# A change to a kernel

A Trainium2 kernel in Tile for eight cores. Each change is traced through the code before it is run; then its result is given, and at the end why.

## The inputs

From the reference program:

~~~python
kernel_name = 'mk_conv_seq_d1_conv_nchw512_r2_6f6ea7'
_drawn_inputs = setup_float32
def setup_float32(seed: int=0):
    np.random.seed(seed)
    _w = jnp.asarray
    def _rec_inputs():
        import jax
        import jax.numpy as jnp
        _gk = jax.random.key(0)
        x = 7.22e-05 + 1 * jax.random.normal(jax.random.fold_in(_gk, 1), (4, 256, 32, 32), jnp.float32)
        return x
    x = _rec_inputs()
    def _L0_conv_setup():
        import jax, jax.numpy as jnp
        import numpy as np
        N_HEADS = 4
        N_GROUPS = 32
        EPS = 1e-05
        def _group_norm(x, w, b):
            bsz, c, h, wd = x.shape
            xg = x.reshape(bsz, N_GROUPS, c // N_GROUPS, h, wd)
            mean = xg.mean(axis=(2, 3, 4), keepdims=True)
            var = xg.var(axis=(2, 3, 4), keepdims=True)
            xg = (xg - mean) * jax.lax.rsqrt(var + EPS)
            x = xg.reshape(bsz, c, h, wd)
            return x * w[None, :, None, None] + b[None, :, None, None]
        def _conv1x1(x, w, b):
            return jnp.einsum('bchw,oc->bohw', x, w) + b[None, :, None, None]
        key = jax.random.key(0)
        ks = jax.random.split(key, 6)
        c = 256
        x = jax.random.normal(ks[0], (4, c, 32, 32), dtype=jnp.float32)
        s = 1.0 / np.sqrt(c)
        wq = jax.random.normal(ks[1], (c, c), dtype=jnp.float32) * s
        wk = jax.random.normal(ks[2], (c, c), dtype=jnp.float32) * s
        wv = jax.random.normal(ks[3], (c, c), dtype=jnp.float32) * s
        wp = jax.random.normal(ks[4], (c, c), dtype=jnp.float32) * s
        zeros = jnp.zeros((c,), dtype=jnp.float32)
        return {'x': x, 'gn_w': jnp.ones((c,), dtype=jnp.float32), 'gn_b': zeros, 'wq': wq, 'bq': zeros, 'wk': wk, 'bk': zeros, 'wv': wv, 'bv': zeros, 'wp': wp, 'bp': zeros}
    _L0_conv_all = _L0_conv_setup()
    _L0_conv_in = {k: v for k, v in _L0_conv_all.items() if k in ('gn_w', 'gn_b', 'wq', 'bq', 'wk', 'bk', 'wv', 'bv', 'wp', 'bp')}
    del _L0_conv_all
    return {'x': x, 'L0_conv_gn_w': _L0_conv_in['gn_w'], 'L0_conv_gn_b': _L0_conv_in['gn_b'], 'L0_conv_wq': _L0_conv_in['wq'], 'L0_conv_bq': _L0_conv_in['bq'], 'L0_conv_wk': _L0_conv_in['wk'], 'L0_conv_bk': _L0_conv_in['bk'], 'L0_conv_wv': _L0_conv_in['wv'], 'L0_conv_bv': _L0_conv_in['bv'], 'L0_conv_wp': _L0_conv_in['wp'], 'L0_conv_bp': _L0_conv_in['bp']}
def setup_float32(seed=0):
    import zlib
    import numpy as np
    out = dict(_drawn_inputs(seed))
    spreads = {'L0_conv_gn_w': (1.0, 0.2),
     'L0_conv_gn_b': (0.0, 0.1),
     'L0_conv_bq': (0.0, 0.8),
     'L0_conv_bk': (0.0, 0.8),
     'L0_conv_bv': (0.0, 0.1),
     'L0_conv_bp': (0.0, 0.1)}
    factors = {}
    for name, (base, spread) in spreads.items():
        noise = np.random.default_rng([zlib.crc32(name.encode()), seed]).standard_normal(out[name].shape)
        drawn = base * np.exp(spread * noise) if base else spread * noise
        out[name] = jnp.asarray(drawn.astype(out[name].dtype))
    for name, factor in factors.items():
        out[name] = (out[name] * factor).astype(out[name].dtype)
    return out
def setup_inputs():
    return {k: jnp.asarray(v).astype(jnp.bfloat16) for k, v in setup_float32(0).items()}
~~~

## The kernel

This version passes the check below.

~~~python
import concourse.bass as bass
import concourse.mybir as mybir
from concourse.libnrt import PhysicalAddress, get_dma_mask_from_physical, logical_to_physical_core_id
BF = mybir.dt.bfloat16
F32 = mybir.dt.float32
AF = mybir.ActivationFunctionType
ALU = mybir.AluOpType
ET = mybir.EngineType
C = 256
T = 1024
NB = 4
EPS = 1e-5
def input_shard_spec():
    return {
        "x": (("core_a", "core_b"), None, None, None),
        "L0_conv_wq": ("hbm", None),
        "L0_conv_wk": ("hbm", None),
        "L0_conv_wv": ("hbm", None),
        "L0_conv_bq": ("hbm",),
        "L0_conv_bk": ("hbm",),
        "L0_conv_bv": ("hbm",),
    }
def kernel(tc, ins, outs):
    nc = tc.nc
    x = ins["x"][:, :, :, :].rearrange("b (ct p) h w -> (b ct) p (h w)", p=128)
    out_v = outs[0][:, :, :, :].rearrange("b (ct p) h w -> p (b ct) (h w)", p=128)
    from contextlib import ExitStack
    with ExitStack() as st:
        cp = st.enter_context(tc.tile_pool(name="cp", bufs=1))
        pp = st.enter_context(tc.tile_pool(name="pp", bufs=4))
        sp = st.enter_context(tc.tile_pool(name="spsum", bufs=3, space=bass.MemoryType.PSUM))
        mp = st.enter_context(tc.tile_pool(name="mpsum", bufs=2, space=bass.MemoryType.PSUM))
        pieces = [(i, 0, 2) for i in range(NB - 1)] + [(NB - 1, 0, 1), (NB - 1, 1, 2)]
        recv = [cp.tile([128, 4, c1 - c0, 256], BF, name=f"recv{i}_{c0}") for i, c0, c1 in pieces]
        arecv = cp.tile([128, NB, 128], BF, name="arecv")
        cc = st.enter_context(
            tc.collective(replica_groups=[list(range(8))], shared_outs=[arecv[:]] + [r[:] for r in recv], sems=2 + NB)
        )
        st.enter_context(tc.manual_schedule(engines={ET.PE, ET.Activation, ET.DVE}))
        mine = nc.tensor.partition_id() % 2
        theirs = 1 - mine
        xt = cp.tile([128, 2, T], BF, name="xt")
        vrow = cp.tile([6, 128], BF, name="vrow")
        vrow2 = cp.tile([3, 128], BF, name="vrow2")
        wn = {n: cp.tile([128, C], BF, name=n + "_n") for n in ("wq", "wk", "wv")}
        wpn = cp.tile([128, 2, C], BF, name="wp_n")
        def ld_x(eng, ct, hh):
            eng.dma_start(out=xt[:, ct, hh * 512 : hh * 512 + 512], in_=x[ct][:, hh * 512 : hh * 512 + 512])
        def ld_w(eng, n):
            eng.dma_start(out=wn[n][:], in_=ins["L0_conv_" + n][:, :])
        def ld_v(eng, n, r, k):
            eng.dma_start(out=vrow[r : r + k, :], in_=ins["L0_conv_" + n][:].rearrange("(k p) -> k p", p=128))
        def ld_v2(eng, n, r, k):
            eng.dma_start(out=vrow2[r : r + k, :], in_=ins["L0_conv_" + n][:].rearrange("(k p) -> k p", p=128))
        nc.scalar.preload_act_table(AF.Sqrt)
        ld_x(nc.sync, 0, 0)
        ld_x(nc.scalar, 0, 1)
        ld_x(nc.sync, 1, 0)
        ld_x(nc.scalar, 1, 1)
        ld_w(nc.sync, "wk")
        ld_w(nc.sync, "wq")
        ld_w(nc.sync, "wv")
        ld_v(nc.sync, "bq", 4, 1)
        ld_v(nc.sync, "bk", 5, 1)
        nc.sync.dma_start(out=wpn[:], in_=ins["L0_conv_wp"][:, :].rearrange("(ot p) c -> p ot c", p=128))
        warm = cp.tile([128, 512], BF, name="warm")
        ident = cp.tile([128, 128], BF, name="ident")
        nc.vector.memset(ident[:], 1.0)
        gmat = cp.tile([128, 128], F32, name="gmat")
        nc.vector.memset(gmat[:], 0.125)
        nc.vector.memset(warm[:], 0.0)
        epsc = cp.tile([128, 1], F32, name="epsc")
        nc.vector.memset(epsc[:], EPS)
        nc.gpsimd.affine_select(out=ident[:], in_=ident[:], compare_op=ALU.is_equal, fill=0.0, base=0, pattern=[[-1, 128]], channel_multiplier=1)
        g3 = gmat[:].rearrange("p (g e) -> p g e", e=8)
        nc.gpsimd.affine_select(out=g3, in_=g3, compare_op=ALU.is_ge, fill=0.0, base=0, pattern=[[-8, 16], [0, 8]], channel_multiplier=1)
        nc.gpsimd.affine_select(out=g3, in_=g3, compare_op=ALU.is_ge, fill=0.0, base=7, pattern=[[8, 16], [0, 8]], channel_multiplier=-1)
        ld_v(nc.gpsimd, "gn_w", 0, 2)
        ld_v(nc.gpsimd, "gn_b", 2, 2)
        ld_v2(nc.gpsimd, "bv", 0, 1)
        ld_v2(nc.gpsimd, "bp", 1, 2)
        v_sb = cp.tile([128, 8, 2, 65], BF, name="v_sb")
        nc.gpsimd.memset(v_sb[:, :, :, 64:65], 1.0)
        wps = mp.tile([128, 512], F32, name="m")
        def spin(n, cols, off=0):
            for _ in range(n):
                nc.tensor.matmul(wps[:, 0:cols], lhsT=warm[:, 0:128], rhs=warm[:, 0:cols], start=True, stop=True)
        for off in (mine, theirs):
            nc.tensor.matmul(wps[:, 0:128], lhsT=warm[:, 0:128], rhs=warm[:, bass.ds(off * 128, 128)], start=True, stop=True)
        spin(5, 512)
        st6 = cp.tile([128, 3, 6], F32, name="st6")
        mv = cp.tile([128, 2, 2], F32, name="mv")
        s2 = cp.tile([128, 2], F32, name="s2")
        sm = cp.tile([128, 2, 2], F32, name="sm")
        junk = cp.tile([128, 2, 512], BF, name="junk")
        def second_moment(out, ct):
            nc.vector.scalar_tensor_tensor(out=out, in0=mv[:, ct, 0:1], scalar=mv[:, ct, 0:1], in1=mv[:, ct, 1:2], op0=ALU.mult, op1=ALU.add)
        nc.vector.bn_stats(out=st6[:, 0, :], in_=xt[:, 0, 0:512])
        nc.vector.bn_aggr(out=mv[:, 0, :], in_=st6[:, 0, :])
        nc.scalar.activation(junk[:, 0, :], xt[:, 0, 512:1024], AF.Copy, scale=1.0 / 1024, accum_out=s2[:, 0:1])
        nc.scalar.activation(junk[:, 1, :], xt[:, 0, 512:1024], AF.Square, scale=1024.0**-0.5, accum_out=s2[:, 1:2])
        nc.vector.bn_stats(out=st6[:, 1, :], in_=xt[:, 1, 0:512])
        nc.vector.bn_stats(out=st6[:, 2, :], in_=xt[:, 1, 512:1024])
        second_moment(mv[:, 0, 1:2], 0)
        nc.vector.bn_aggr(out=mv[:, 1, :], in_=st6[:, 1:3, :].rearrange("p a b -> p (a b)"))
        nc.vector.scalar_tensor_tensor(out=sm[:, 0, :], in0=mv[:, 0, :], scalar=0.5, in1=s2[:], op0=ALU.mult, op1=ALU.add)
        second_moment(sm[:, 1, 1:2], 1)
        nc.vector.tensor_copy(sm[:, 1, 0:1], mv[:, 1, 0:1])
        gps = mp.tile([128, 2, 2], F32, name="m")
        wT = sp.tile([128, 2, 3, 128], BF, name="s")
        for w, n in enumerate(("wk", "wq", "wv")):
            for ct in range(2):
                nc.tensor.transpose(wT[:, ct, w, :], wn[n][:, ct * 128 : ct * 128 + 128], ident[:])
        spin(1, 256)
        nc.tensor.matmul(gps[:].rearrange("p a b -> p (a b)"), lhsT=gmat[:], rhs=sm[:].rearrange("p a b -> p (a b)"), start=True, stop=True)
        vps = sp.tile([128, 6], BF, name="s")
        nc.tensor.transpose(vps[:], vrow[:], ident[0:6, 0:6])
        wr = cp.tile([128, 2, 3, 128], BF, name="wr")
        wt = cp.tile([128, 2, 3, 128], BF, name="wt")
        nvar = cp.tile([128, 2], F32, name="nvar")
        std = cp.tile([128, 2], F32, name="std")
        rstd = cp.tile([128, 2], F32, name="rstd")
        xn = cp.tile([128, 2, T], BF, name="xn")
        vcol = cp.tile([128, 6], F32, name="vcol")
        vcol2 = cp.tile([128, 3], F32, name="vcol2")
        gbb = cp.tile([128, 2], BF, name="gbb")
        def centre(ct, hh):
            sl = slice(hh * 512, hh * 512 + 512)
            nc.vector.tensor_scalar(out=xn[:, ct, sl], in0=xt[:, ct, sl], scalar1=gps[:, ct, 0:1], scalar2=None, op0=ALU.subtract)
        for ct in range(2):
            nc.vector.tensor_scalar(out=nvar[:, ct : ct + 1], in0=gps[:, ct, 0:1], scalar1=gps[:, ct, 0:1], scalar2=gps[:, ct, 1:2], op0=ALU.mult, op1=ALU.subtract)
        nc.scalar.copy(wr[:], wT[:])
        nc.scalar.activation(std[:], nvar[:], AF.Sqrt, scale=-1.0, bias=epsc[:])
        nc.scalar.copy(vcol[:], vps[:])
        nc.scalar.copy(gbb[:], vps[:, 2:4])
        nc.scalar.preload_act_table(AF.Exp)
        centre(0, 0)
        centre(1, 0)
        nc.vector.reciprocal(rstd[:], std[:])
        def scale_w(eng, ct, lo, hi):
            eng.tensor_scalar(out=wt[:, ct, lo:hi, :], in0=wr[:, ct, lo:hi, :], scalar1=rstd[:, ct : ct + 1], scalar2=vcol[:, ct : ct + 1], op0=ALU.mult, op1=ALU.mult)
        scale_w(nc.vector, 0, 0, 2)
        scale_w(nc.vector, 1, 0, 2)
        spin(20, 128)
        bps = mp.tile([128, 3], F32, name="m")
        for k, w in enumerate((1, 0, 2)):
            for ct in range(2):
                nc.tensor.matmul(bps[:, k : k + 1], lhsT=wr[:, ct, w, :], rhs=gbb[:, ct : ct + 1], start=(k == 0 and ct == 0), stop=(k == 2 and ct == 1), skip_group_check=True)
        bias = cp.tile([128, 3], F32, name="bias")
        nc.vector.tensor_tensor(out=bias[:, 0:2], in0=bps[:, 0:2], in1=vcol[:, 4:6], op=ALU.add)
        centre(0, 1)
        centre(1, 1)
        for ct in range(2):
            scale_w(nc.gpsimd, ct, 2, 3)
        k_sb = cp.tile([128, T], BF, name="k_sb")
        q_sb = cp.tile([128, 8, 128], BF, name="q_sb")
        def mm_k(ps, hh):
            for ct in range(2):
                nc.tensor.matmul(ps, lhsT=wt[:, ct, 0, :], rhs=xn[:, ct, hh * 512 : hh * 512 + 512], start=(ct == 0), stop=(ct == 1))
        def mm_q(ps, i0, n, which):
            for ct in range(2):
                xv = xn[:, ct, :].rearrange("p (i r) -> p i r", r=256)
                nc.tensor.matmul(ps, lhsT=wt[:, ct, 1, :], rhs=xv[:, i0 : i0 + n, bass.ds(which * 128, 128)], start=(ct == 0), stop=(ct == 1))
        def ev_q(ps, b0, n):
            nc.vector.tensor_scalar(out=q_sb[:, b0 : b0 + n, :], in0=ps, scalar1=bias[:, 0:1], scalar2=None, op0=ALU.add)
        def mm_v(ps, t0):
            for t in range(4):
                for ct in range(2):
                    nc.tensor.matmul(ps[:, t, :], lhsT=xn[:, ct, (t0 + t) * 128 : (t0 + t) * 128 + 128], rhs=wt[:, ct, 2, :], start=(ct == 0), stop=(ct == 1))
        def ev_v(ps, t0):
            nc.vector.tensor_copy(v_sb[:, t0 : t0 + 4, :, 0:64], ps[:].rearrange("p t (h d) -> p t h d", d=64))
        s_t = {}
        e_t = {}
        av_t = {}
        def mm_s(n):
            b, g = n // 2, n % 2
            s = s_t[n] = sp.tile([128, 2, 4, 128], F32, name="s")
            for t4 in range(4):
                t = 4 * g + t4
                for j in range(2):
                    nc.tensor.matmul(s[:, j, t4, :], lhsT=k_sb[64 * j : 64 * j + 64, t * 128 : t * 128 + 128], rhs=q_sb[64 * j : 64 * j + 64, b, :], start=True, stop=True)
        def do_exp(n):
            e = e_t[n] = pp.tile([128, 2, 4, 128], BF, name="e")
            if n == 15:
                for lo, hi in ((0, 3), (3, 4)):
                    nc.scalar.activation(e[:, :, lo:hi], s_t[n][:, :, lo:hi], AF.Exp, scale=0.125)
            else:
                nc.scalar.activation(e[:], s_t[n][:], AF.Exp, scale=0.125)
        bank = {}
        def mm_av(n):
            b, g = n // 2, n % 2
            if g == 0:
                bank[b] = mp.tile([128, 512], F32, name="m") if b < 7 else sp.tile([128, 512], F32, name="s")
            av = bank[b][:, 0:130].rearrange("p (j d) -> p j d", d=65)
            for t4 in range(4):
                for j in range(2):
                    nc.tensor.matmul(
                        av[:, j, :],
                        lhsT=e_t[n][:, j, t4, :],
                        rhs=v_sb[:, 4 * g + t4, j, :],
                        start=(g == 0 and t4 == 0 and j == 0),
                        stop=(g == 1 and t4 == 3 and j == 1),
                        skip_group_check=True,
                    )
        a_t = {}
        atp = cp.tile([128, NB, 128], BF, name="atp")
        ato = cp.tile([128, NB, 128], BF, name="ato")
        def norm(b):
            av = bank[b][:, 0:130].rearrange("p (j d) -> p j d", d=65)
            r = pp.tile([128, 2], F32, name="r")
            nc.vector.reciprocal(r[:], av[:, :, 64])
            a_t[b] = pp.tile([128, 2, 64], BF, name="a")
            nc.vector.tensor_tensor(out=a_t[b][:], in0=av[:, :, 0:64], in1=r[:].unsqueeze(2).to_broadcast([128, 2, 64]), op=ALU.mult)
        def transp(b):
            tps = bank[b][:, 128:256]
            nc.tensor.matmul(tps, lhsT=a_t[b][:].rearrange("p h d -> p (h d)"), rhs=ident[:], start=True, stop=True)
            dst = atp if b < NB else ato
            nc.vector.tensor_scalar(out=dst[:, b % NB, :], in0=tps, scalar1=bias[:, 2:3], scalar2=None, op0=ALU.add)
        wpt = cp.tile([128, 2, 2, 128], BF, name="wpt")
        def wp_turn():
            ps = mp.tile([128, 4, 128], BF, name="m")
            for k, off in enumerate((mine, theirs)):
                for ot in range(2):
                    nc.tensor.transpose(ps[:, 2 * k + ot, :], wpn[:, ot, bass.ds(off * 128, 128)], ident[:])
            nc.vector.tensor_copy(wpt[:].rearrange("p a b c -> p (a b) c"), ps[:])
        def proj(i):
            b = NB + i
            if i == NB - 1:
                other = sp.tile([128, 2, 4, 128], F32, name="s")
                ops = [bank[b][:, 256:384], other[:, 0, 0, :]]
            else:
                ops = [bank[b][:, 256:384], bank[b][:, 384:512]]
            for k in range(3):
                for ot in range(2):
                    if k == 0:
                        xv = xt[:, ot, i * 256 : i * 256 + 256]
                        lhsT, rhs = ident[:], xv[:, bass.ds(mine * 128, 128)]
                    elif k == 1:
                        lhsT, rhs = wpt[:, 1, ot, :], arecv[:, i, :]
                    else:
                        lhsT, rhs = wpt[:, 0, ot, :], ato[:, i, :]
                    first = k == 0 and (ot == 0 or i == NB - 1)
                    nc.tensor.matmul(ops[ot], lhsT=lhsT, rhs=rhs, start=first, stop=(k == 2), skip_group_check=True)
            if i < NB - 2:
                nc.vector.tensor_tensor(out=recv[i][:, 0, :, 0:128], in0=bank[b][:, 256:512].rearrange("p (o q) -> p o q", o=2), in1=vcol2[:, 1:3].unsqueeze(2).to_broadcast([128, 2, 128]), op=ALU.add)
            elif i == NB - 2:
                for ot in range(2):
                    nc.scalar.activation(recv[i][:, 0, ot, 0:128], ops[ot], AF.Identity, bias=vcol2[:, 1 + ot : 2 + ot])
            else:
                nc.scalar.activation(recv[i][:, 0, 0, 0:128], ops[0], AF.Identity, bias=vcol2[:, 1:2])
                nc.vector.tensor_scalar(out=recv[i + 1][:, 0, 0, 0:128], in0=ops[1], scalar1=vcol2[:, 2:3], scalar2=None, op0=ALU.add)
        def late_vectors():
            vps2 = mp.tile([128, 3], BF, name="m")
            nc.tensor.transpose(vps2[:], vrow2[:], ident[0:3, 0:3])
            nc.vector.tensor_copy(vcol2[:], vps2[:])
            nc.vector.tensor_tensor(out=bias[:, 2:3], in0=bps[:, 2:3], in1=vcol2[:, 0:1], op=ALU.add)
        pb = sp.tile([128, 2, 512], F32, name="s")
        pc = sp.tile([128, 2, 512], F32, name="s")
        q01 = mp.tile([128, 2, 128], F32, name="m")
        mm_k(pb[:, 0, :], 0)
        nc.scalar.activation(k_sb[:, 0:512], pb[:, 0, :], AF.Identity, bias=bias[:, 1:2])
        mm_q(q01[:], 0, 2, theirs)
        ev_q(q01[:], 0, 2)
        mm_k(pc[:, 0, :], 1)
        nc.vector.tensor_scalar(out=k_sb[:, 512:1024], in0=pc[:, 0, :], scalar1=bias[:, 1:2], scalar2=None, op0=ALU.add)
        mm_s(0)
        do_exp(0)
        late_vectors()
        va = mp.tile([128, 4, 128], F32, name="m")
        mm_s(1)
        do_exp(1)
        mm_s(2)
        mm_v(va, 0)
        ev_v(va, 0)
        vb = mp.tile([128, 4, 128], F32, name="m")
        mm_v(vb, 4)
        ev_v(vb, 4)
        q23 = mp.tile([128, 2, 128], F32, name="m")
        mm_q(q23[:], 2, 2, theirs)
        ev_q(q23[:], 2, 2)
        for b in range(2 * NB):
            for n in (2 * b + 3, 2 * b + 4):
                if n < 16:
                    mm_s(n)
            for n in (2 * b + 2, 2 * b + 3):
                if n < 16:
                    do_exp(n)
            if 0 < b < 7:
                transp(b - 1)
            if b == NB:
                for arm in tc.SwitchCoreId([ET.Pool, ET.SP], n=128):
                    rank = arm.logical % 8
                    phys = logical_to_physical_core_id(arm.logical - rank + (rank ^ 1))
                    dst = PhysicalAddress.from_phys(phys)
                    mask = get_dma_mask_from_physical(int(arm) % 128, phys)
                    back = get_dma_mask_from_physical(phys, int(arm) % 128)
                    cc.remote_dma(arecv[:], atp[:], remote_sem=cc.sems[0], pid=dst.pnc, routing_id=dst.rid, dma_engine_mask=mask)
                    cc.wait_inc(cc.sems[0], bin(back).count("1"), acquire=[arecv[:]])
            if b == 7:
                mm_av(14)
                transp(6)
                mm_av(15)
                norm(7)
                proj(NB - 2)
                break
            mm_av(2 * b)
            mm_av(2 * b + 1)
            norm(b)
            if b == 1:
                qo = mp.tile([128, 512], F32, name="m")
                mm_q(qo[:], 0, 4, mine)
                ev_q(qo[:], 4, 4)
            if b == 3:
                wp_turn()
            if b >= NB + 1:
                proj(b - 1 - NB)
        transp(2 * NB - 1)
        proj(NB - 1)
        for arm in tc.SwitchCoreId([ET.Pool, ET.SP], n=128):
            rank = arm.logical % 8
            bt, h = rank // 2, rank % 2
            if rank:
                phys = logical_to_physical_core_id(arm.logical - rank)
                dst = PhysicalAddress.from_phys(phys)
                mask = get_dma_mask_from_physical(int(arm) % 128, phys)
                for k, (i, c0, c1) in enumerate(pieces):
                    for c in range(c1 - c0):
                        cc.remote_dma(recv[k][:, bt, c, h * 128 : h * 128 + 128], recv[k][:, 0, c, 0:128], remote_sem=cc.sems[1 + k], pid=dst.pnc, routing_id=dst.rid, dma_engine_mask=mask)
            else:
                total = 0
                for r_ in range(1, 8):
                    m = get_dma_mask_from_physical(logical_to_physical_core_id(arm.logical + r_), int(arm) % 128)
                    total += bin(m).count("1")
                for k, (i, c0, c1) in enumerate(pieces):
                    cc.wait_inc(cc.sems[1 + k], total * (c1 - c0), acquire=[recv[k][:]])
                    ov = out_v[:, :, i * 256 : i * 256 + 256].rearrange("p (b c) t -> p b c t", c=2)
                    nc.sync.dma_start(out=ov[:, :, c0:c1, :], in_=recv[k][:])
~~~

## The check

Each version is built for the chip and then run in the instruction-level simulator with its race detector on. The run must end, and the outputs must be finite and agree with the reference within bounds. A version can fail by a data race, a semaphore race, a deadlock, NaN or inf, wrong values, a read of memory that it has not written, or a refusal by the build. The simulator fills memory that was never written with NaN and refuses most reads of bytes that still belong to an earlier tile. Tile gives a tile its slot at its first write; tiles of one tag take their slots in the order in which the code first writes them, while other ready work may be reordered; a deadlock over slots is found when the kernel is built.

## Change 1, to the kernel above

~~~diff
--- before.py
+++ after.py
@@ -9,6 +9,7 @@
 C = 256
 T = 1024
 NB = 4
+ORDER = [("p", 0), ("p", 1), ("p", 2), ("o", 0), ("p", 3), ("o", 1), ("o", 2), ("o", 3)]
 EPS = 1e-5
 def input_shard_spec():
     return {
@@ -32,9 +33,9 @@
         mp = st.enter_context(tc.tile_pool(name="mpsum", bufs=2, space=bass.MemoryType.PSUM))
         pieces = [(i, 0, 2) for i in range(NB - 1)] + [(NB - 1, 0, 1), (NB - 1, 1, 2)]
         recv = [cp.tile([128, 4, c1 - c0, 256], BF, name=f"recv{i}_{c0}") for i, c0, c1 in pieces]
-        arecv = cp.tile([128, NB, 128], BF, name="arecv")
+        arecv = [cp.tile([128, 2, 128], BF, name=f"arecv{k}") for k in range(2)]
         cc = st.enter_context(
-            tc.collective(replica_groups=[list(range(8))], shared_outs=[arecv[:]] + [r[:] for r in recv], sems=2 + NB)
+            tc.collective(replica_groups=[list(range(8))], shared_outs=[a[:] for a in arecv] + [r[:] for r in recv], sems=2 + len(pieces))
         )
         st.enter_context(tc.manual_schedule(engines={ET.PE, ET.Activation, ET.DVE}))
         mine = nc.tensor.partition_id() % 2
@@ -174,11 +175,13 @@
         av_t = {}
         def mm_s(n):
             b, g = n // 2, n % 2
+            kind, i = ORDER[b]
+            qb = i + NB * (kind == "o")
             s = s_t[n] = sp.tile([128, 2, 4, 128], F32, name="s")
             for t4 in range(4):
                 t = 4 * g + t4
                 for j in range(2):
-                    nc.tensor.matmul(s[:, j, t4, :], lhsT=k_sb[64 * j : 64 * j + 64, t * 128 : t * 128 + 128], rhs=q_sb[64 * j : 64 * j + 64, b, :], start=True, stop=True)
+                    nc.tensor.matmul(s[:, j, t4, :], lhsT=k_sb[64 * j : 64 * j + 64, t * 128 : t * 128 + 128], rhs=q_sb[64 * j : 64 * j + 64, qb, :], start=True, stop=True)
         def do_exp(n):
             e = e_t[n] = pp.tile([128, 2, 4, 128], BF, name="e")
             if n == 15:
@@ -187,12 +190,12 @@
             else:
                 nc.scalar.activation(e[:], s_t[n][:], AF.Exp, scale=0.125)
         bank = {}
-        def mm_av(n):
+        def mm_av(n, k0=0, k1=4):
             b, g = n // 2, n % 2
-            if g == 0:
+            if b not in bank:
                 bank[b] = mp.tile([128, 512], F32, name="m") if b < 7 else sp.tile([128, 512], F32, name="s")
             av = bank[b][:, 0:130].rearrange("p (j d) -> p j d", d=65)
-            for t4 in range(4):
+            for t4 in range(k0, k1):
                 for j in range(2):
                     nc.tensor.matmul(
                         av[:, j, :],
@@ -214,8 +217,9 @@
         def transp(b):
             tps = bank[b][:, 128:256]
             nc.tensor.matmul(tps, lhsT=a_t[b][:].rearrange("p h d -> p (h d)"), rhs=ident[:], start=True, stop=True)
-            dst = atp if b < NB else ato
-            nc.vector.tensor_scalar(out=dst[:, b % NB, :], in0=tps, scalar1=bias[:, 2:3], scalar2=None, op0=ALU.add)
+            kind, i = ORDER[b]
+            dst = atp if kind == "p" else ato
+            nc.vector.tensor_scalar(out=dst[:, i, :], in0=tps, scalar1=bias[:, 2:3], scalar2=None, op0=ALU.add)
         wpt = cp.tile([128, 2, 2, 128], BF, name="wpt")
         def wp_turn():
             ps = mp.tile([128, 4, 128], BF, name="m")
@@ -224,25 +228,27 @@
                     nc.tensor.transpose(ps[:, 2 * k + ot, :], wpn[:, ot, bass.ds(off * 128, 128)], ident[:])
             nc.vector.tensor_copy(wpt[:].rearrange("p a b c -> p (a b) c"), ps[:])
         def proj(i):
-            b = NB + i
+            b = ORDER.index(("o", i))
             if i == NB - 1:
-                other = sp.tile([128, 2, 4, 128], F32, name="s")
-                ops = [bank[b][:, 256:384], other[:, 0, 0, :]]
+                ops0 = mp.tile([128, 512], F32, name="m")
+                ops1 = sp.tile([128, 512], F32, name="s")
+                ops = [ops0[:, 0:128], ops1[:, 0:128]]
             else:
-                ops = [bank[b][:, 256:384], bank[b][:, 384:512]]
+                t = bank[b] if i < NB - 2 else sp.tile([128, 512], F32, name="s")
+                ops = [t[:, 256:384], t[:, 384:512]]
             for k in range(3):
                 for ot in range(2):
                     if k == 0:
                         xv = xt[:, ot, i * 256 : i * 256 + 256]
                         lhsT, rhs = ident[:], xv[:, bass.ds(mine * 128, 128)]
                     elif k == 1:
-                        lhsT, rhs = wpt[:, 1, ot, :], arecv[:, i, :]
+                        lhsT, rhs = wpt[:, 1, ot, :], arecv[i // 2][:, i % 2, :]
                     else:
                         lhsT, rhs = wpt[:, 0, ot, :], ato[:, i, :]
                     first = k == 0 and (ot == 0 or i == NB - 1)
                     nc.tensor.matmul(ops[ot], lhsT=lhsT, rhs=rhs, start=first, stop=(k == 2), skip_group_check=True)
             if i < NB - 2:
-                nc.vector.tensor_tensor(out=recv[i][:, 0, :, 0:128], in0=bank[b][:, 256:512].rearrange("p (o q) -> p o q", o=2), in1=vcol2[:, 1:3].unsqueeze(2).to_broadcast([128, 2, 128]), op=ALU.add)
+                nc.vector.tensor_tensor(out=recv[i][:, 0, :, 0:128], in0=t[:, 256:512].rearrange("p (o q) -> p o q", o=2), in1=vcol2[:, 1:3].unsqueeze(2).to_broadcast([128, 2, 128]), op=ALU.add)
             elif i == NB - 2:
                 for ot in range(2):
                     nc.scalar.activation(recv[i][:, 0, ot, 0:128], ops[ot], AF.Identity, bias=vcol2[:, 1 + ot : 2 + ot])
@@ -265,57 +271,67 @@
         nc.vector.tensor_scalar(out=k_sb[:, 512:1024], in0=pc[:, 0, :], scalar1=bias[:, 1:2], scalar2=None, op0=ALU.add)
         mm_s(0)
         do_exp(0)
-        late_vectors()
         va = mp.tile([128, 4, 128], F32, name="m")
         mm_s(1)
         do_exp(1)
         mm_s(2)
         mm_v(va, 0)
         ev_v(va, 0)
+        mm_s(3)
         vb = mp.tile([128, 4, 128], F32, name="m")
         mm_v(vb, 4)
         ev_v(vb, 4)
         q23 = mp.tile([128, 2, 128], F32, name="m")
         mm_q(q23[:], 2, 2, theirs)
         ev_q(q23[:], 2, 2)
-        for b in range(2 * NB):
+        late_vectors()
+        def trade(k):
+            for arm in tc.SwitchCoreId([ET.Pool, ET.SP], n=128):
+                rank = arm.logical % 8
+                phys = logical_to_physical_core_id(arm.logical - rank + (rank ^ 1))
+                dst = PhysicalAddress.from_phys(phys)
+                mask = get_dma_mask_from_physical(int(arm) % 128, phys)
+                back = get_dma_mask_from_physical(phys, int(arm) % 128)
+                cc.remote_dma(arecv[k][:], atp[:, 2 * k : 2 * k + 2, :], remote_sem=cc.sems[k], pid=dst.pnc, routing_id=dst.rid, dma_engine_mask=mask)
+                cc.wait_inc(cc.sems[k], bin(back).count("1"), acquire=[arecv[k][:]])
+        for b in range(6):
             for n in (2 * b + 3, 2 * b + 4):
-                if n < 16:
+                if n > 3:
                     mm_s(n)
             for n in (2 * b + 2, 2 * b + 3):
-                if n < 16:
-                    do_exp(n)
-            if 0 < b < 7:
+                do_exp(n)
+            if b:
                 transp(b - 1)
-            if b == NB:
-                for arm in tc.SwitchCoreId([ET.Pool, ET.SP], n=128):
-                    rank = arm.logical % 8
-                    phys = logical_to_physical_core_id(arm.logical - rank + (rank ^ 1))
-                    dst = PhysicalAddress.from_phys(phys)
-                    mask = get_dma_mask_from_physical(int(arm) % 128, phys)
-                    back = get_dma_mask_from_physical(phys, int(arm) % 128)
-                    cc.remote_dma(arecv[:], atp[:], remote_sem=cc.sems[0], pid=dst.pnc, routing_id=dst.rid, dma_engine_mask=mask)
-                    cc.wait_inc(cc.sems[0], bin(back).count("1"), acquire=[arecv[:]])
-            if b == 7:
-                mm_av(14)
-                transp(6)
-                mm_av(15)
-                norm(7)
-                proj(NB - 2)
-                break
+            if b == 2:
+                trade(0)
+            if b == 5:
+                trade(1)
             mm_av(2 * b)
             mm_av(2 * b + 1)
             norm(b)
-            if b == 1:
+            if b == 0:
                 qo = mp.tile([128, 512], F32, name="m")
                 mm_q(qo[:], 0, 4, mine)
                 ev_q(qo[:], 4, 4)
-            if b == 3:
+            if b == 2:
                 wp_turn()
-            if b >= NB + 1:
-                proj(b - 1 - NB)
-        transp(2 * NB - 1)
-        proj(NB - 1)
+            if b == 4:
+                proj(0)
+        mm_s(15)
+        for n in (14, 15):
+            do_exp(n)
+        mm_av(12)
+        transp(5)
+        mm_av(13)
+        norm(6)
+        proj(1)
+        mm_av(14)
+        transp(6)
+        mm_av(15)
+        norm(7)
+        proj(2)
+        transp(7)
+        proj(3)
         for arm in tc.SwitchCoreId([ET.Pool, ET.SP], n=128):
             rank = arm.logical % 8
             bt, h = rank // 2, rank % 2
@@ -325,13 +341,13 @@
                 mask = get_dma_mask_from_physical(int(arm) % 128, phys)
                 for k, (i, c0, c1) in enumerate(pieces):
                     for c in range(c1 - c0):
-                        cc.remote_dma(recv[k][:, bt, c, h * 128 : h * 128 + 128], recv[k][:, 0, c, 0:128], remote_sem=cc.sems[1 + k], pid=dst.pnc, routing_id=dst.rid, dma_engine_mask=mask)
+                        cc.remote_dma(recv[k][:, bt, c, h * 128 : h * 128 + 128], recv[k][:, 0, c, 0:128], remote_sem=cc.sems[2 + k], pid=dst.pnc, routing_id=dst.rid, dma_engine_mask=mask)
             else:
                 total = 0
                 for r_ in range(1, 8):
                     m = get_dma_mask_from_physical(logical_to_physical_core_id(arm.logical + r_), int(arm) % 128)
                     total += bin(m).count("1")
                 for k, (i, c0, c1) in enumerate(pieces):
-                    cc.wait_inc(cc.sems[1 + k], total * (c1 - c0), acquire=[recv[k][:]])
+                    cc.wait_inc(cc.sems[2 + k], total * (c1 - c0), acquire=[recv[k][:]])
                     ov = out_v[:, :, i * 256 : i * 256 + 256].rearrange("p (b c) t -> p b c t", c=2)
                     nc.sync.dma_start(out=ov[:, :, c0:c1, :], in_=recv[k][:])
~~~

### Trace

1. The diff, in order.
   - `ORDER` is a new table of slice kinds.
   - `arecv` becomes two `[128, 2, 128]` tiles; `sems` goes from 6 to `2 + len(pieces)` = 7.
   - `mm_s` indexes `q_sb` through `ORDER`.
   - `mm_av` gains a `t4` range and allocates when `b not in bank`.
   - `transp` picks `atp` or `ato` through `ORDER`.
   - `proj` finds its bank through `ORDER`; `proj(2)` takes a new tag `s` tile, and `proj(3)` takes tiles of tags `m` and `s`.
   - `late_vectors` moves after `q23`; `mm_s(3)` moves earlier.
   - The loop is shortened to six trips with an unrolled tail, and there are two `trade` calls.
   - The final sends and waits use `cc.sems[2 + k]`.

2. Semaphores. `pieces` has five entries, so `2 + k` runs 2..6 and the trades use 0 and 1: seven indices for seven semaphores. Each trade adds `mask` engine increments to the peer's `cc.sems[k]`, and the peer waits for `bin(back).count("1")`, where `back` is computed for the opposite direction. Sender and receiver are `rank ^ 1` of each other, so the counts describe the same transfer. Could trade 1's increments satisfy trade 0's wait? They land on another semaphore. The Trainium skill's DMA page warns against two in-flight DMAs sharing one semaphore; here each trade has its own. In the final gather, sends and waits both moved by one, so piece k still counts `total * (c1 - c0)`.

3. Query indices. Slice order is p0, p1, p2, o0, p3, o1, o2, o3, with `qb` = 0, 1, 2, 4, 3, 5, 6, 7. `mm_s(0)` to `mm_s(3)` read `q_sb` 0 and 1, written from `q01`. `mm_s(4)` in trip 0 reads index 2, written by `ev_q(q23[:], 2, 2)` before the loop. `mm_s(6)` in trip 1 reads index 4; `ev_q(qo[:], 4, 4)` stands at the end of trip 0. `mm_s(8)` in trip 2 reads index 3, from `q23`. The early `mm_s(3)` needs keys 512..1023, already issued after `pc`. Every writer precedes its reader.

4. Coverage. Scores: 0..3 before the loop; 4 in trip 0 since `n > 3` drops 3; 5, 6 in trip 1; 13, 14 in trip 5; 15 after. Exponentials: 0, 1; then 2..13; then 14, 15. `mm_av`: 0..11 in the loop, 12..15 in the tail. `norm`: 0..5, 6, 7. `transp`: 0..4, then 5, 6, 7. Nothing is dropped or repeated.

5. Tag `m`, two slots, up to the loop. `bps` now stays live across `va`, `vb` and `q23`, because `late_vectors` reads `bps[:, 2:3]`. Would `va` need the slot of `bps`, which is released only behind it? If slots rotated strictly, the old code's `vps2` would also have needed the slot of `bps` before its last read; allocation is instead from the free slots. So `q01`, `va`, `vb`, `q23`, `vps2` pass through the other slot in turn. Each is emptied by a DVE instruction depending only on its own PE writes and earlier work: `ev_q`, `ev_v`, `ev_v`, `ev_q`, then the `vcol2` copy. No cycle.

6. Tag `m` in the loop.
   - Trip 0: `bank[0]` and `qo` hold the two slots.
   - Trip 1: `qo` is emptied and `transp(0)` ends `bank[0]` before `bank[1]`.
   - Trip 2: `transp(1)` ends `bank[1]`; `bank[2]`, then `ps` of `wp_turn`.
   - Trip 3: `transp(2)` ends `bank[2]`, then `bank[3]` (o0), held until `proj(0)`.
   - Trip 4: `bank[4]` takes the slot beside it; `proj(0)` then ends `bank[3]`.
   - Trip 5: `transp(4)` ends `bank[4]`; `bank[5]` (o1) is held until `proj(1)`.
   - Tail: `mm_av(12)` takes the free slot for `bank[6]`. `proj(1)` ends `bank[5]` and `transp(6)` ends `bank[6]`, so `ops0` finds one.
   At most two are live at each point, and no release waits behind the allocation needing it.

7. Tag `s`, three slots of two banks. `s1` and `s2` reuse `pb` and `pc` after their evacuations; `s3` waits for `do_exp(0)`. In general `s(n)` waits for exponential n-3: `mm_s(4)` for exp 1, `mm_s(6)` for exp 3, `mm_s(14)` for exp 11, `mm_s(15)` for exp 12. Those exponentials need only scores already issued and an `e` slot. The tail adds `bank[7]`, the tile of `proj(2)`, and `ops1`, which can follow scores 13, 14 and 15, all with exponentials issued before `mm_av(12)`. No slot is short.

8. Tag `e`, four slots. Exp 4 waits for `mm_av(0)`, exp 12 for `mm_av(8)` in trip 4, exp 14 for `mm_av(10)` in trip 5, exp 15 for `mm_av(11)`. PE reaches each without needing that exponential: `mm_s(15)` stands between but needs only exp 12. This closes.

9. Trades. `trade(0)` in trip 2 follows `transp(0)` and `transp(1)`, which fill `atp` 0 and 1. `trade(1)` in trip 5 follows `transp(2)` and `transp(4)`, which fill 2 and 3; `transp(3)` goes to `ato[0]`. Could Pool or SP run trade 1 first and strand `proj(0)`? Trade 1 depends on `transp(4)`, whose matmul follows `proj(0)` on in-order PE, and `proj(0)` needs `arecv[0]`. Trade 1 cannot become ready first. Trade 0 needs nothing from a later trade on either core, so the pair completes symmetrically. `transp(2)` then writes `atp[:, 2, :]`, disjoint from the bytes trade 0 reads.

10. `proj` operands. `ORDER.index` gives 3, 5, 6, 7. `proj(0)` and `proj(1)` use `arecv[0]`, columns 0 and 1; `proj(2)` and `proj(3)` use `arecv[1]`; `acquire` names the tile. `ato` 0..3 come from `transp` 3, 5, 6, 7, each issued before its `proj`. `wpt` is written in trip 2, before trip 4. `t` is read only for `i < NB - 2`, where it is set.

11. Accumulation bits. In `proj(2)` both halves lie in bytes 1024..2047 of one bank; only `ot == 0` starts. The Trainium skill's PSUM page says the start clears the whole bank's bits over the quadrants written, so the `ot == 1` half overwrites first and adds afterwards. In `proj(0)` and `proj(1)` the start meets a bank whose `av` and transposed part have finished accumulating. `proj(3)` uses separate tiles, each with its own start. `mm_av` still starts only on the first product; the default `k0, k1` covers all four `t4`.

12. `late_vectors` now runs before the loop, so `bias[:, 2:3]` precedes `transp(0)` in trip 1 and `vcol2` precedes `proj(0)`. Evacuations read PSUM with ScalarE or VectorE, and same-bank pairs are tracked by Tile.

13. No fault was found. The riskiest new access is the PE read of `arecv[0]` in `proj(0)`, in the middle of the loop; `cc.wait_inc(cc.sems[k], ..., acquire=[arecv[k][:]])` closes it. The longer life of `bps` is the next risk, closed by the one-slot chain of step 5. The forecast is a pass, with a residue for collective behaviour not printed.

Verdict before the run: it passes the check (chance of passing: 83 in 100).

### Result

The version passed the check.

## Why change 1 passed

A near version deadlocked:

~~~text
concourse.bass_interp.DeadlockException: Deadlock detected!
Tile m_360 (needed by I-361, InstMatmult from kernel.py::164) is waiting for a slot of tag 'm' (without tag= or offset=, a tile's tag is its name) of pool 'mpsum' (bufs=2); all of that tag's slots are held by m_232, m_339.
If the tiles on a line above must be live at the same time, raise bufs= for their tag or give some of them another tag.
Core 0, ins I-362, InstMatmult from kernel.py::164 deadlocked waiting for instruction I-361, InstMatmult from kernel.py::164 to start in instruction I-362
[cut]
~~~

From that version to this one:

~~~diff
--- before.py
+++ after.py
@@ -285,4 +285,5 @@
         mm_q(q23[:], 2, 2, theirs)
         ev_q(q23[:], 2, 2)
+        late_vectors()
         def trade(k):
             for arm in tc.SwitchCoreId([ET.Pool, ET.SP], n=128):
@@ -313,6 +314,4 @@
                 mm_q(qo[:], 0, 4, mine)
                 ev_q(qo[:], 4, 4)
-            if b == 1:
-                late_vectors()
             if b == 2:
                 wp_turn()
~~~

The place that could most easily have broken is tag `m`, which has two slots. `bps` holds one of them until its last reader inside `late_vectors`, `in0=bps[:, 2:3]`.

The version that passes calls `late_vectors()` directly after `ev_q(q23[:], 2, 2)`. Both slots are therefore free for trip 0, where `bank[0]` takes one and the `qo` tile takes the other. `bank[0]` is held until `transp(0)`, which stands in trip 1.

The near version called `late_vectors()` at the end of trip 1 instead. In trip 0 it had `bps`, `bank[0]` and `qo` to place. The message fits: `m_360`, needed by matmult I-361, waits while `m_232` and `m_339` hold both slots. The names are not printed, but line 164 of the version is the matmult of `mm_q`, and I-361 and I-362 are its two `ct` steps. Tiles and instructions share one count, and the 20 numbers between `m_339` and `m_360` are the 16 products of `mm_av(0)` and `mm_av(1)` and the two tiles and two instructions of `norm(0)`. So `m_360` is `qo`, `m_339` is `bank[0]`, and `m_232` is `bps`, the only other tile of the tag still to be read. `transp(0)` and `late_vectors()` both stand later on PE, which `manual_schedule` keeps in code order, so neither slot could be released.

The rule, from the message, is that tiles of one tag live at the same time cannot exceed `bufs`. With the early call, the one free slot passes through `q01`, `va`, `vb`, `q23` and `vps2`, each emptied by a DVE read that stands before the next tile is written.

On a chip. No chip run of this version is shown, and a pass in the simulator leaves that open.

The trace in hindsight. The forecast was right. Steps 5 and 6 decided it: step 5 followed the free slot of tag `m` beside `bps`, and step 6 counted at most two live tiles at each point.

One remark in step 10 is too narrow: `t` is also sliced into `ops` for `proj(2)`, not only read for `i < NB - 2`. It is set there too, so nothing turned on it. 

The reasoning leaves one link implicit. Step 6's "`bank[0]` and `qo` hold the two slots" needs `bps` gone. Step 5 names `late_vectors` as the reader that keeps `bps` live and step 12 puts that call before the loop, but no step joins the two to say that the slot is free by trip 0. Step 12 ties the early call only to `bias` and `vcol2`. Step 13 ranked the read of `arecv[0]` above the slot that the near version ran out of.

The result settles the doubts over trade order for the simulator only.

To carry over. When a change moves the last reader of a PSUM tile across allocations of the same tag, count the live tiles at each allocation, including the older tile whose reader moved, against `bufs`.
